# A change to a kernel

A Trainium2 kernel in Tile. Each change is traced through the code before it is run; then its result is given, and at the end why.

## The inputs

From the reference program:

~~~python
kernel_name = 'mk_seq_postln_d1_jaxref_r4_0c7530'
_drawn_inputs = setup_inputs
def setup_inputs(seed: int=0):
    np.random.seed(seed)
    _w = jnp.asarray
    def _L0_attn_setup():
        import jax, jax.numpy as jnp
        import numpy as np
        B, T, D = (1, 1024, 256)
        H, KD, VD = (16, 64, 64)
        MIN_THETA, MAX_THETA = (1.0, 10000.0)
        def _sin_cos(t, d, dtype):
            half = d // 2
            p = jnp.arange(half, dtype=dtype) / (half - 1)
            thetas = MIN_THETA * (MAX_THETA / MIN_THETA) ** p
            pos = jnp.arange(t, dtype=dtype)[:, None] / thetas[None, :]
            return (jnp.sin(pos), jnp.cos(pos))
        def _rope(x, sin, cos):
            d = x.shape[-1] // 2
            x_hi, x_lo = (x[..., :d], x[..., d:])
            y_lo = x_lo * cos + x_hi * sin
            y_hi = x_hi * cos - x_lo * sin
            return jnp.concatenate([y_lo, y_hi], axis=-1)
        key = jax.random.key(seed)
        k0, k1, k2 = jax.random.split(key, 3)
        x = jax.random.normal(k0, (B, T, D), dtype=jnp.float32)
        W_in = jax.random.normal(k1, ((2 * KD + VD) * H, D), dtype=jnp.float32) * 0.02
        b_in = jnp.zeros(((2 * KD + VD) * H,), dtype=jnp.float32)
        W_out = jax.random.normal(k2, (D, H * VD), dtype=jnp.float32) * 0.02
        b_out = jnp.zeros((D,), dtype=jnp.float32)
        return {'x': x, 'W_in': W_in, 'b_in': b_in, 'W_out': W_out, 'b_out': b_out}
    _L0_attn_in = _L0_attn_setup()
    def _L0_ffn_setup():
        import jax, jax.numpy as jnp
        import numpy as np
        N_EXPERTS = 16
        TOP_K = int(N_EXPERTS * 0.2)
        EPS = 1e-12
        key = jax.random.key(seed)
        ks = jax.random.split(key, 6)
        B, T, D, H, E = (4, 256, 256, 512, N_EXPERTS)
        x = jax.random.normal(ks[0], (B, T, D), dtype=jnp.float32)
        gate = jax.random.normal(ks[1], (D, E), dtype=jnp.float32)
        W1 = jax.random.normal(ks[2], (E, D, H), dtype=jnp.float32) * (1.0 / np.sqrt(D))
        b1 = jax.random.normal(ks[3], (E, H), dtype=jnp.float32) * 0.02
        W2 = jax.random.normal(ks[4], (E, H, D), dtype=jnp.float32) * (1.0 / np.sqrt(H))
        b2 = jax.random.normal(ks[5], (E, D), dtype=jnp.float32) * 0.02
        return {'x': x, 'gate': gate, 'W1': W1, 'b1': b1, 'W2': W2, 'b2': b2}
    _L0_ffn_in = _L0_ffn_setup()
    _d = {'L0_attn_x': _L0_attn_in['x'], 'L0_attn_W_in': _L0_attn_in['W_in'], 'L0_attn_b_in': _L0_attn_in['b_in'], 'L0_attn_W_out': _L0_attn_in['W_out'], 'L0_attn_b_out': _L0_attn_in['b_out'], 'L0_ffn_gate': _L0_ffn_in['gate'], 'L0_ffn_W1': _L0_ffn_in['W1'], 'L0_ffn_b1': _L0_ffn_in['b1'], 'L0_ffn_W2': _L0_ffn_in['W2'], 'L0_ffn_b2': _L0_ffn_in['b2']}
    _x0 = _d['L0_attn_x']
    _d['L0_attn_x'] = jax.random.normal(jax.random.fold_in(jax.random.key(seed), 1), (4, 1024, 256), dtype=_x0.dtype)
    del _x0
    return _d
def setup_inputs(seed=0):
    import zlib
    import numpy as np
    out = dict(_drawn_inputs(seed))
    spreads = {'L0_attn_b_in': (0.0, 0.1), 'L0_attn_b_out': (0.0, 0.1)}
    factors = {'L0_ffn_b1': 5.124, 'L0_ffn_b2': 3.541}
    for name, (base, spread) in spreads.items():
        noise = np.random.default_rng([zlib.crc32(name.encode()), seed]).standard_normal(out[name].shape)
        drawn = base * np.exp(spread * noise) if base else spread * noise
        out[name] = jnp.asarray(drawn.astype(out[name].dtype))
    for name, factor in factors.items():
        out[name] = (out[name] * factor).astype(out[name].dtype)
    return out
~~~

## The kernel

This version passes the check below. Parts that the changes do not touch are left out, as marked.

~~~python
from contextlib import ExitStack
import numpy as np
import concourse.bass as bass
import concourse.tile as tile
from concourse import mybir
from concourse._compat import with_exitstack
from concourse.bass import ds, ts
from concourse.masks import make_causal_mask, make_identity
FP = mybir.dt.float32
I32 = mybir.dt.int32
AF = mybir.ActivationFunctionType
ALU = mybir.AluOpType
AX = mybir.AxisListType
PSUM = bass.MemoryType.PSUM
NO_SYNC = mybir.DependencyInfo(mybir.DependencyClass.NoSync, mybir.DependencyReason.DATA)
P = 128
B, T, D = 4, 1024, 256
H, KD = 16, 64
NP = H // 2
HF = H * KD
DC = D // P
TC = T // P
NG = T // 512
NT = B * T
E, TOPK, FF = 16, 3, 512
FC = FF // P
NTC = NT // P
NTB = NT // 512
LN_EPS = 1e-5
GATE_EPS = 1e-12
BIG = 1e30
S_BITS = 8
S = 1 << S_BITS
SH = S // P
NTILE = (TOPK * NT + E * (S - 1)) // S
NUSUAL = TOPK * NT // S + E // 2
REG = NT // S
NBLK = E * REG + 1
# ... lines 39 to 43 left out
WROW = B2_AT + D
SCALE = -0.125
def layernorm(nc, pool, acc, c0, n, eps_t):
    stats = pool.tile([P, n, 6], FP, tag=f"ln_stats{n}")
    mv = pool.tile([P, n, 2], FP, tag=f"ln_mv{n}")
# ... lines 49 to 52 left out
    std = pool.tile([P, n], FP, tag=f"ln_std{n}")
    nc.scalar.activation(std, mv[:, :, 1], AF.Sqrt, bias=eps_t)
    rstd = pool.tile([P, n], FP, tag=f"ln_rstd{n}")
# ... lines 56 to 64 left out
):
    nc = tc.nc
    with ExitStack() as ctx:
        def pool(name, bufs, **kw):
            return ctx.enter_context(tc.tile_pool(name=name, bufs=bufs, **kw))
        xp = pool("a_x", 3)
# ... lines 71 to 73 left out
        qkp = pool("a_qk", 2)
# ... lines 75 to 79 left out
        yp = pool("a_y", 2)
# ... lines 81 to 87 left out
        def load_x(b, g):
            xts[b, g] = xp.tile([P, DC, 512], FP, tag="xT", name="xT")
            return nc.sync.dma_start(out=xts[b, g], in_=xT_v[b, :, :, ts(g, 512)])
        def load_acc(b):
            accs[b] = ap_.tile([P, TC, D], FP, tag="acc", name="acc")
            late(nc.sync.dma_start(out=accs[b], in_=x_v[b]))
        wqk, wv, wo = {}, {}, {}
        def load_qk(n):
            wqk[n] = wp.tile([P, DC, 2, P], FP, tag="wqk", name="wqk")
            return nc.sync.dma_start(out=wqk[n], in_=w_qk[n % NP])
        def load_v(n):
            wv[n] = wp.tile([P, DC, 2 * P], FP, tag="wv", name="wv")
            return nc.sync.dma_start(out=wv[n], in_=w_v[n % NP // 2])
        def load_o(n):
            wo[n] = wop.tile([P, D], FP, tag="wo", name="wo")
            return nc.sync.dma_start(out=wo[n], in_=w_outT[ts(n % NP, P)])
        load_x(0, 0)
        load_qk(0)
        load_x(0, 1)
        bqk = cp.tile([P, 2, NP], FP, tag="bqk")
        bv = cp.tile([P, NP], FP, tag="bv")
        cos = rp.tile([P, T], FP, tag="cos")
        sin = rp.tile([P, T], FP, tag="sin")
# ... lines 111 to 115 left out
        mask = cp.tile([P, 512], FP, tag="mask")
        nc.gpsimd.memset(mask[:, : 512 - P], 0.0)
        make_causal_mask(nc, mask[:, 512 - P :], BIG / SCALE)
        bo = cp.tile([P, D], FP, tag="bo")
        def load_rest():
            late(nc.sync.dma_start(out=bv, in_=b_v))
            late(nc.sync.dma_start(out=bo, in_=b_out.partition_broadcast(P)))
            load_acc(0)
        def load_router():
            router.start(late)
            for d in (x_b, *sums):
                late(nc.sync.dma_start(
                    out=d[NT:].rearrange("(p h) d -> p (h d)", p=P), in_=zero
                ))
        def residual(b, h):
            a = accs[b][:, ts(h, TC // 2), :]
            after(nc.gpsimd.tensor_tensor(
                a, a, bo.unsqueeze(1).to_broadcast([P, TC // 2, D]), ALU.add,
            ), "divide")
        def normalise(b, small):
            layernorm(nc, small, accs[b], 0, TC, eps_t)
            for d in ([x_a] if b < B - 1 else []) + [x_b, sums[0]]:
                nc.sync.dma_start(
                    out=d[ds(b * T, T)].rearrange("(c p) d -> p c d", p=P), in_=accs[b]
                )
            late(nc.sync.dma_start(
                out=sums[1][ds(b * T, T)].rearrange("(p c) d -> p (c d)", p=P)
                .rearrange("p (k n) -> p k n", n=512),
                in_=zero.unsqueeze(1).to_broadcast([P, T * D // (P * 512), 512]),
            ))
        rot = {}
        raws, swps = {}, {}
        def project(n, i, g):
            b, p = divmod(n, NP)
            if i == 0:
                half = rot[n, 0, g] = qkp.tile([P, 512], FP, tag=f"rotq{g}", name="rotq")
                part = raw = qkp.tile([P, 512], FP, tag="rawq", name="rawq", bufs=1)
                whole = True
            else:
                whole = (n, 1) in rot
                if not whole:
                    rot[n, 1] = qkp.tile([P, T], FP, tag="rotk", name="rotk")
                    raws[n] = qkp.tile([P, T], FP, tag="rawk", name="rawk", bufs=1)
                half, raw = rot[n, 1][:, ts(g, 512)], raws[n]
                part = raw[:, ts(g, 512)]
            ps = ps_s.tile([P, 512], FP, tag="s", name="pp")
            for c in range(DC):
                nc.tensor.matmul(
                    ps, lhsT=wqk[n][:, c, i, :], rhs=xts[b, g][:, c, :],
                    start=(c == 0), stop=(c == DC - 1),
                )
            bias = bqk[:, i, p : p + 1]
            nc.scalar.activation(part, ps, AF.Identity, bias=bias)
            m = nc.vector.scalar_tensor_tensor(
                half, ps, bias, sin[:, ts(g, 512)], ALU.add, ALU.mult
            )
            if n:
                after(m, "inverse")
            if whole:
                if i == 0:
                    swp = swps[n, 0, g] = qkp.tile([P, 512], FP, tag="swq", name="swq")
                else:
                    swp = swps[n, 1] = qkp.tile([P, T], FP, tag="swk", name="swk", bufs=1)
                for r in range(4):
                    nc.sync.dma_start(out=swp[ts(r, 32), :], in_=raw[ts(r ^ 1, 32), :])
        def rotate(n, i, g=None):
            key = (n, i) if i else (n, i, g)
            swp, res = swps.pop(key), rot[key]
            eng = nc.vector if n == 0 and i else nc.gpsimd
            first = eng.tensor_tensor(
                swp, swp, cos if i else cos[:, ts(g, 512)], ALU.mult
            )
            if "divide" in order:
                after(first, "divide")
            eng.tensor_tensor(res, res, swp, ALU.add)
        def values(n, cc):
            b = n // NP
            v = vp.tile([P, 2, 2, P], FP, tag="v", name="v")
            ps = ps_s.tile([P, 2, 2 * P], FP, tag="s", name="vv")
            for u in range(2):
                for c in range(DC):
                    nc.tensor.matmul(
                        ps[:, u, :],
                        lhsT=xts[b, cc // 2][:, c, ts(cc % 2 * 2 + u, P)], rhs=wv[n][:, c, :],
                        start=(c == 0), stop=(c == DC - 1),
                    )
            nc.scalar.copy(v.rearrange("p i u d -> p u i d"), ps.rearrange("p u (i d) -> p u i d", i=2))
            if n // 2 not in vds:
                vds[n // 2] = v_d.tile([NG, 2, 32, 2, 4, 2 * P], FP, tag="v_d", name="v_d")
            for i in range(2):
                nc.sync.dma_start(
                    out=vds[n // 2][cc // 2, i, :, cc % 2].rearrange("q k d -> k q d"),
                    in_=v[:, i],
                )
        vds, vrs = {}, {}
        def spread(n, g):
            vr = vrs[n, g] = vrp.tile([P, 16, P], FP, tag=f"v{g}", name="vr")
            for a in range(4):
                late(nc.sync.dma_start(out=vr[ts(a, 32)], in_=vds[n // 2][g, n % 2].rearrange("q c k d -> q (c k d)")))
        probs = {}
        def scores(n, qcs):
            k = rot[n, 1]
            parts = []
            for hh in range(2):
                pr = pp.tile([P, T], FP, tag="p", name="p")
                at = 0
                for qc in qcs:
                    probs[n, qc, hh] = pr[:, ds(at, (qc + 1) * P)]
                    at += (qc + 1) * P
            for qc in qcs:
                w = (qc + 1) * P
                for k0 in range(0, w, 512):
                    n_k = min(512, w - k0)
                    for hh in range(2):
                        if qcs == (1, 0) and qc == 0:
                            s = parts[hh][4][:, 2 * P :]
                        else:
                            s = ps_s.tile([P, 512], FP, tag="s", name="s")
                        parts.append((qc, hh, k0, n_k, s))
                        nc.tensor.matmul(
                            s[:, :n_k], lhsT=rot[n, 0, qc // 4][ts(hh, KD), ts(qc % 4, P)],
                            rhs=k[ts(hh, KD), ds(k0, n_k)], start=True, stop=True,
                        )
            nmax, ends = {}, []
            for qc, hh, k0, n_k, s in parts:
                last = k0 + n_k == (qc + 1) * P
                m = sp.tile([P, 1], FP, tag=f"nmax{hh}", name="nmax")
                order["scores"] = nc.vector.tensor_tensor_reduce(
                    out=probs[n, qc, hh][:, ds(k0, n_k)], in0=s[:, :n_k],
                    in1=mask[:, 512 - n_k :] if last else zero[:, :n_k], scale=SCALE,
                    scalar=3e38 if k0 == 0 else nmax[qc, hh],
                    op0=ALU.add, op1=ALU.min, accum_out=m,
                )
                nmax[qc, hh] = m
                if last:
                    pr = probs[n, qc, hh]
                    if hh == 0:
                        rsum = sp.tile([P, 2], FP, tag="rsum", name="rsum")
                        ends.append((qc, rsum))
                    nc.scalar.activation(
                        pr, pr, AF.Exp, bias=m, scale=-1.0, accum_out=rsum[:, hh : hh + 1]
                    )
            return ends
        order = {}
        def after(i, kind):
            tc.add_manual_dep(i.ins, order[kind].ins.name, NO_SYNC, reason="issue order")
            return i
        def divide(n, ends, kind):
            for qc, rsum in ends:
                rinv = sp.tile([P, 2], FP, tag="rinv", name="rinv")
                order["inverse"] = after(nc.vector.reciprocal(rinv, rsum), kind)
                for hh in range(2):
                    pr = probs[n, qc, hh]
                    order["divide"] = router.behind = nc.gpsimd.tensor_scalar(
                        pr, pr, rinv[:, hh : hh + 1], 1.0, ALU.mult, ALU.mult
                    )
        turned = {}
        def turn(n, i, hh, kind):
            if n not in turned:
                turned[n] = (
                    tp.tile([P, 2, 4, 29, 32], FP, tag="first", name="t_first"),
                    tp.tile([P, 2, 4, 13, 32], FP, tag="last", name="t_last"),
                )
            pr = probs.pop((n, i, hh))
            for h, (t, step) in enumerate(zip(turned[n], (7, 3))):
                n_j = min(4, i + 1 - 4 * h)
                if n_j <= 0:
                    continue
                order["turn"] = router.on_dve = after(nc.vector.transpose(
                    t[:, hh, :, ds(i - 4 * h, n_j, step=step), :],
                    pr[:, ds(512 * h, n_j * P)].rearrange("p (j u q) -> p u j q", u=4, q=32),
                ), kind)
        st = {}
        def product(n, j):
            if j == TC - 1:
                st[n] = [ps_y.tile([P, 512], FP, tag="y", name="y_ps") for _ in range(4)]
            h, jh = divmod(j, 4)
            t = turned[n][h]
            at = jh * (8 - 4 * h)
            for u in range(4):
                for hh in range(2):
                    for a in range(4):
                        if j == TC - 1 and a < u:
                            continue
                        nc.tensor.matmul(
                            st[n][a][ts(hh, KD), ds(32 * j, 32 * (TC - j))],
                            lhsT=vrs[n, h][ts(a, 32), jh // 2 * 8 + 2 * u + jh % 2, ts(hh, KD)],
                            rhs=t[ts(a, 32), hh, u, ds(at, TC - j), :],
                            start=(j == TC - 1 and u == 0), stop=(j == 0 and u == 3),
                            skip_group_check=True,
                        )
        def close(n):
            p = n % NP
            yT = yp.tile([P, TC, 4, 32], FP, tag="yT")
            for a, y in enumerate(st.pop(n)):
                nc.scalar.activation(
                    yT[:, :, a, :], y[:, : 2 * P].rearrange("p (i q) -> p i q", q=32),
                    AF.Identity, bias=bv[:, p : p + 1],
                )
            st[n] = yT.rearrange("p i a q -> p (i a q)")
        def out(n, h):
            ps = ps_s.tile([P, 2, D], FP, tag="s", name="oo")
            for v in range(2):
                nc.tensor.matmul(
                    ps[:, v, :], lhsT=st[n][:, ts(2 * h + v, P)], rhs=wo[n],
                    start=True, stop=True,
                )
            return accs[n // NP][:, ds(2 * h, 2), :], ps
        chunks = [(7,), (6,), (5,), (4,), (3, 2), (1, 0)]
        n_slots = len(chunks)
        n_pairs = B * NP
        for i, g in ((1, 0), (1, 1), (0, 1), (0, 0)):
            project(0, i, g)
        rotate(0, 1)
        rotate(0, 0, 1)
        for cc in (2, 3):
            values(0, cc)
        load_rest()
        plan = {}
        first = []
        def one_of(n):
            return 0 <= n < n_pairs
        with tc.manual_schedule(engines={mybir.EngineType.PE}):
            for n in range(n_pairs + 2):
                b, p = divmod(n, NP)
                if n == 2:
                    load_router()
                for k in range(n_slots):
                    m, js = (n - 1, ((4,), (3, 2), (1, 0))[k]) if k < 3 else (n, (10 - k,))
                    ends = scores(n, chunks[k]) if one_of(n) else []
                    if one_of(m):
                        for j in js:
                            product(m, j)
                        if k == 2:
                            close(m)
                    part = None
                    if k in (0, 3, 4, 5) and one_of(n - 1 - (k == 0)):
                        part = out(n - 1 - (k == 0), (k - 3) % 4 if k else 3)
                    m, kk = divmod(n * n_slots + k - 2, n_slots)
                    last = "scores"
                    for hh in range(2):
                        if one_of(m):
                            for qc in chunks[kk]:
                                turn(m, qc, hh, last)
                            last = "turn"
                        if hh == 0 and part:
                            a, ps = part
                            order["sum"] = after(nc.vector.tensor_tensor(a, ps, a, ALU.add), last)
                            last = "sum"
                    divide(n, ends, last)
                    if k == 0 and one_of(n + 2) and n % 2 == 0:
                        late(load_v(n + 2))
                    if k == 1 and one_of(n):
                        late(load_o(n))
                        spread(n, 1)
                    if k == 4 and one_of(n):
                        spread(n, 0)
                    if k == 5 and one_of(n + 2):
                        late(load_qk(n + 2))
                    if one_of(n + 1):
                        if k < 4:
                            project(n + 1, *((1, 0), (1, 1), (0, 1), (0, 0))[k])
                        if k == 2:
                            rotate(n + 1, 1)
                        elif k == 4:
                            rotate(n + 1, 0, 1)
                    if k == 0 and one_of(n):
                        rotate(n, 0, 0)
                    m = n + 2 - n % 2
                    if k in (4, 5) and one_of(m):
                        values(m, 2 * (n % 2) + k - 4)
                    if k in (1, 2) and n == 0:
                        values(0, k - 1)
                    if k in (0, 4):
                        if n < 2 and k == 4 * (1 - n):
                            residual(0, n)
                        if p == NP - 1 and b + 1 < B:
                            residual(b + 1, k // 4)
                    for go in plan.pop((n, k), []):
                        go()
                    if k == 1 and p == 1 and 0 < b < B:
                        normalise(b - 1, sp)
                        steps, place, scatters = router.batch(
                            b - 1, accs[b - 1], ps_s, "s", ps_s, "s"
                        )
                        for i, go in enumerate(steps):
                            plan[n + i // 2, (3, 5, 1, 3)[i]] = [go]
                        plan[n + 2, 3] = [place]
                        for i in range(6):
                            plan[n + 3 + i // 2, 1 + i % 2 * 2] = scatters[4 * i : 4 * i + 4]
                        if b == B - 1:
                            plan[n + 6, 1] = [lambda: first.extend(router.first_list())]
                            plan[n + 6, 3] = [
                                lambda: first[1](router.on_dve), lambda: first[2](ps_s, "s")
                            ]
                if b + 1 < B:
# ... lines 412 to 415 left out
                    if p == 6:
                        late(load_x(b + 1, 1))
            assert not plan
        return first[0], accs[B - 1], lambda small: normalise(B - 1, small)
class Router:
    def __init__(self, tc, ctx, ident, given, table):
        self.tc, self.nc = tc, tc.nc
        self.ident, self.given, self.table = ident, given, table
        self.kp = ctx.enter_context(tc.tile_pool(name="r_keep", bufs=1))
        self.rp = ctx.enter_context(tc.tile_pool(name="r_tmp", bufs=1))
    def start(self, late):
        nc = self.nc
        def const(name, shape, pool=self.kp):
            a = self.given[name]
            t = pool.tile(shape, FP, tag=name, name=name)
            late(nc.sync.dma_start(out=t, in_=a.partition_broadcast(P) if len(a.shape) == 1 else a))
            return t
        c = self.consts = {
            "dump": const("dump", [P, S], self.rp),
# ... lines 435 to 441 left out
        self.gate_sb = self.kp.tile([P, DC, E], FP, tag="gate", name="gate_sb")
# ... lines 443 to 445 left out
        c["ones"] = self.kp.tile([P, P], FP, tag="ones", name="ones")
        nc.vector.memset(c["ones"], 1.0)
        c["base_blk"] = self.kp.tile([P, E], FP, tag="base_blk", name="base_blk")
        nc.vector.tensor_scalar_mul(c["base_blk"], c["base"], 1.0 / S)
        self.at = self.kp.tile([P, E], FP, tag="at", name="at")
        nc.vector.tensor_copy(self.at, c["base"])
        self.zeros = self.kp.tile([P, E * TC], FP, tag="zeros", name="zeros")
        nc.vector.memset(self.zeros, 0.0)
        rows = self.rp.tile([P, S, 2], FP, tag="rows", name="blank")
# ... lines 455 to 461 left out
    def batch(self, b, acc, ps_t, t_tag, ps_p, p_tag):
        nc, rp, kp, tc = self.nc, self.rp, self.kp, self.tc
        full = [P, TC, E]
        lg = rp.tile(full, FP, tag="lg", name="lg")
        st = {}
        def bc(t):
            return t.unsqueeze(2).to_broadcast(full)
        def turn(tb):
            t = rp.tile([P, DC, 512], FP, tag="x2T", name="x2T")
            for c in range(DC):
                ps = ps_t.tile([P, 512], FP, tag=t_tag, name="x2_ps")
                for u in range(4):
                    nc.tensor.transpose(ps[:, ts(u, P)], acc[:, tb * 4 + u, ts(c, P)], self.ident)
                if c % 2:
                    nc.vector.tensor_copy(t[:, c, :], ps)
                else:
                    nc.scalar.copy(t[:, c, :], ps)
            st["x2T"] = t
        def logits(tb):
            ps = ps_p.tile([P, 4, E], FP, tag=p_tag, name="lg_ps")
            for u in range(4):
                for c in range(DC):
                    nc.tensor.matmul(
                        ps[:, u, :], lhsT=st["x2T"][:, c, ts(u, P)], rhs=self.gate_sb[:, c, :],
                        start=(c == 0), stop=(c == DC - 1),
                    )
            nc.vector.tensor_copy(lg[:, ts(tb, 4), :], ps)
            if tb == 1:
                choose()
        def choose():
            m = rp.tile([P, TC], FP, tag="m", name="m")
            nc.vector.tensor_reduce(m, lg, AX.X, ALU.max)
            nc.vector.tensor_tensor(lg, lg, bc(m), ALU.subtract)
            pr = rp.tile(full, FP, tag="pr", name="pr")
            nc.scalar.activation(pr, lg, AF.Exp)
            s = rp.tile([P, TC], FP, tag="s", name="s")
# ... lines 498 to 500 left out
            gr = rp.tile([P, TOPK, TC], FP, tag="gr", name="gr")
            tmp = rp.tile(full, FP, tag="tmp", name="tmp")
            picks = rp.tile(full, FP, tag="picks", name="picks")
            hots = []
            rank_b = self.consts["rank"].unsqueeze(1).to_broadcast(full)
            for r in range(TOPK):
                hot = rp.tile(full, FP, tag=f"hot{r}", name=f"hot{r}")
# ... lines 508 to 525 left out
            pair = rp.tile([P, TOPK, TC, 2], FP, tag="pair", name="pair", bufs=2)
# ... lines 527 to 534 left out
        def place():
            ps = ps_p.tile([P, 2, TC, E], FP, tag=p_tag, name="cnt_ps")
# ... lines 537 to 540 left out
            tot = rp.tile([P, E, TC], FP, tag="tot", name="tot")
            nc.vector.tensor_copy(tot, ps[:, 1, :, :].rearrange("p c e -> p e c"))
            slot = rp.tile(full, FP, tag="slot", name="slot")
            nc.vector.tensor_copy(slot, ps[:, 0, :, :])
            upto = rp.tile([P, E, TC], FP, tag="upto", name="upto")
# ... lines 546 to 550 left out
            shift = rp.tile([P, E], FP, tag="shift", name="shift")
# ... lines 552 to 557 left out
            slots = rp.tile([P, TOPK, TC], I32, tag="slots", name="slots")
# ... lines 559 to 563 left out
        def scatter(c, r):
# ... lines 565 to 573 left out
            tc.add_manual_dep(
# ... lines 575 to 578 left out
        ], place, [lambda c=c, r=r: scatter(c, r) for c in range(TC) for r in range(TOPK)]
    def count(self):
        cnt = self.rp.tile([P, E], FP, tag="cnt", name="cnt")
        self.nc.vector.tensor_tensor(cnt, self.at, self.consts["base"], ALU.subtract)
        return cnt
    def blocks(self, cnt, tag):
        nc = self.nc
        i = self.rp.tile([P, E], I32, tag="int", name="int")
        nc.vector.tensor_copy(i, cnt)
        nc.vector.tensor_scalar(
            i, i, S_BITS, S_BITS, ALU.logical_shift_right, ALU.logical_shift_left
        )
        out = self.kp.tile([P, E], FP, tag=tag, name=tag)
        nc.vector.tensor_copy(out, i)
        nc.vector.tensor_scalar_mul(out, out, 1.0 / S)
        return out
    def upto(self, n, tag):
        nc = self.nc
        incl = self.kp.tile([P, E], FP, tag=tag + "i", name=tag + "i")
        nc.vector.tensor_tensor_scan(incl, n, self.zeros[:, :E], 0.0, ALU.add, ALU.add)
        excl = self.kp.tile([P, E], FP, tag=tag + "e", name=tag + "e")
        nc.vector.tensor_tensor(excl, incl, n, ALU.subtract)
        return incl, excl
    def tiles(self, k, n_tiles, first, n, incl, excl):
        nc, rp, kp = self.nc, self.rp, self.kp
        step = rp.tile([P, E], FP, tag="step", name="step")
# ... lines 605 to 607 left out
        rise = rp.tile([P, E], FP, tag="rise", name="rise")
# ... lines 609 to 612 left out
        past = rp.tile([P, E], FP, tag="past", name="past")
        nc.vector.tensor_scalar(past, incl, self.consts["part"], 1.0, ALU.is_le, ALU.mult)
        nc.vector.tensor_tensor(past, past, rise, ALU.mult)
        blk = rp.tile([P, 1], FP, tag="blk", name="blk")
        nc.vector.tensor_reduce(blk, past, AX.X, ALU.add)
        nc.vector.tensor_tensor(blk, blk, step[:, 0:1], ALU.add)
        nc.vector.tensor_tensor(blk, blk, self.consts["part"], ALU.add)
        nc.vector.tensor_scalar_min(blk, blk, float(NBLK - 1))
        idx = rp.tile([P, 1], I32, tag="idx", name="idx")
        nc.vector.tensor_copy(idx, blk)
        np_ = -(-n_tiles // 32) * 32
        rows = rp.tile([P, S, 2], FP, tag="rows", name="rows")
# ... lines 625 to 629 left out
        self.tc.add_manual_dep(i.ins, self.behind.ins.name, NO_SYNC, reason="issue order")
        le = rp.tile([P, NL2, E], FP, tag="le", name="le")[:, :n_tiles, :]
# ... lines 632 to 635 left out
        et = rp.tile([P, NL2], FP, tag="et", name="et")[:, :n_tiles]
        nc.vector.tensor_reduce(et, le, AX.X, ALU.add)
        nc.vector.tensor_scalar_min(et, et, float(E - 1))
        expert = kp.tile([P, n_tiles], I32, tag=f"expert{k}", name=f"expert{k}")
        nc.vector.tensor_copy(expert, et)
        plain = rp.tile([P, 2, S], FP, tag="plain", name="plain")
        ids = kp.tile([P, SH, n_tiles], I32, tag=f"ids{k}", name=f"ids{k}")
        gates = kp.tile([P, SH, n_tiles], FP, tag=f"gates{k}", name=f"gates{k}")
        def part(behind):
            i = nc.vector.tensor_copy(plain[:np_], rows[:np_].rearrange("p q j -> p j q"))
            self.tc.add_manual_dep(i.ins, behind.ins.name, NO_SYNC, reason="issue order")
        def turn(ps_pool, tag):
            ps = ps_pool.tile([P, 2, SH, np_], FP, tag=tag, name="ids_ps")
            for j in range(2):
                for h in range(SH):
                    nc.tensor.transpose(
                        ps[:, j, h, :], plain[:np_, j, ts(h, P)], self.ident[:np_, :np_]
                    )
            nc.vector.tensor_copy(ids, ps[:, 0, :, :n_tiles])
            nc.vector.tensor_copy(gates, ps[:, 1, :, :n_tiles])
        return (expert, ids, gates), part, turn
    def first_list(self):
        full = self.blocks(self.count(), "full")
        incl, excl = self.upto(full, "f")
        out = self.tiles(0, NL1, None, full, incl, excl)
        done = self.kp.tile([P, E], FP, tag="done", name="done")
        self.nc.vector.tensor_scalar(done, excl, -1.0, float(NL1), ALU.mult, ALU.add)
        self.nc.vector.tensor_scalar_max(done, done, 0.0)
        self.nc.vector.tensor_tensor(done, done, full, ALU.min)
        self.done = done
        return out
    def second_list(self):
        nc = self.nc
        cnt = self.count()
        nc.vector.tensor_scalar_add(cnt, cnt, float(S - 1))
        n = self.blocks(cnt, "rest")
        nc.vector.tensor_tensor(n, n, self.done, ALU.subtract)
        incl, excl = self.upto(n, "r")
        self.used = self.kp.tile([P, 1], I32, tag="used", name="used")
        nc.vector.tensor_copy(self.used, incl[:, E - 1 : E])
        return self.tiles(1, NL2, self.done, n, incl, excl)
def moe(tc, router, first, last_norm, acc, ident, eps_t, wall, x_a, x_b, sums, out):
    nc = tc.nc
    with ExitStack() as ctx:
        def pool(name, bufs, **kw):
            return ctx.enter_context(
                tc.tile_pool(name=name, bufs=bufs, reuse_waits="tile", **kw)
            )
        xp = pool("m_x", 6)
        wp = pool("m_w", 5)
        xgp = pool("m_xg", 2)
        hp = pool("m_h", 2)
        yp = pool("m_y", 6)
        op = pool("m_out", NTC // 4)
        sp = pool("m_small", 3)
        ps_t = pool("ps_t", 2, space=PSUM)
        ps_h = pool("ps_h", 3, space=PSUM)
        ps_o = pool("ps_o", 2, space=PSUM)
        ps_r = pool("ps_r", 1, space=PSUM)
        wall_v = wall.rearrange("(e p) r -> e p r", p=P)
        st = {}
        lists = [first, None]
        def of(t):
            return (lists[0], t) if t < NL1 else (lists[1], t - NL1)
        def behind(i):
            tc.add_manual_dep(i.ins, router.behind.ins.name, NO_SYNC, reason="issue order")
            return i
        def load(t):
            (expert, ids, _), i = of(t)
            w = wp.tile([P, WROW], FP, tag="w", name="w")
            e = nc.sync.value_load(expert[0:1, i : i + 1], min_val=0, max_val=E - 1)
            nc.sync.dma_start(out=w, in_=wall_v[ds(e, 1)].rearrange("o p r -> (o p) r"))
            x = xp.tile([P, SH, D], FP, tag="x", name="x")
            for h in range(SH):
                router.behind = behind(nc.gpsimd.indirect_dma_start(
                    out=x[:, h, :], out_offset=None, in_=x_a if t < NL1 else x_b,
                    in_offset=bass.IndirectOffsetOnAxis(ap=ids[:, h, i : i + 1], axis=0),
                ))
            st[t] = [w, x]
        def turn(t):
            x = st[t][1]
            ps = ps_t.tile([P, DC, S], FP, tag="t")
            for c in range(DC):
                for h in range(SH):
                    nc.tensor.transpose(ps[:, c, ts(h, P)], x[:, h, ts(c, P)], ident)
            xg = xgp.tile([P, DC, S], FP, tag="xg")
            nc.vector.tensor_copy(xg, ps)
            st[t].append(xg)
        def hidden(t):
            w, _, xg = st[t]
            hid = hp.tile([P, FC, S], FP, tag="hid")
            for f0 in range(0, FC, 2):
                ps = ps_h.tile([P, 2, S], FP, tag="h")
                for f in range(f0, f0 + 2):
                    for c in range(DC):
                        nc.tensor.matmul(
                            ps[:, f - f0, :], lhsT=w[:, ds(c * FF + f * P, P)], rhs=xg[:, c, :],
                            start=(c == 0), stop=(c == DC - 1),
                        )
                for f in range(f0, f0 + 2):
                    nc.scalar.activation(
                        hid[:, f, :], ps[:, f - f0, :], AF.Relu, bias=w[:, ds(B1_AT + f, 1)]
                    )
            st[t].append(hid)
        def expert_out(t):
            w, _, _, hid = st.pop(t)
            (_, ids, gates), i = of(t)
            ps = ps_o.tile([P, SH, D], FP, tag="o")
            for h in range(SH):
                for f in range(FC):
                    nc.tensor.matmul(
                        ps[:, h, :], lhsT=hid[:, f, ts(h, P)], rhs=w[:, ds(W2_AT + f * D, D)],
                        start=(f == 0), stop=(f == FC - 1),
                    )
            y = yp.tile([P, SH, D], FP, tag="y")
            nc.vector.tensor_tensor(
                y, ps, w[:, ds(B2_AT, D)].unsqueeze(1).to_broadcast([P, SH, D]), ALU.add
            )
            before = None
            for h in range(SH):
                router.on_dve = nc.vector.tensor_scalar(
                    y[:, h, :], y[:, h, :], gates[:, h, i : i + 1], 1.0, ALU.mult, ALU.mult
                )
            for h in range(SH):
                s = behind(nc.gpsimd.indirect_dma_start(
                    out=sums[t % 2], out_offset=bass.IndirectOffsetOnAxis(ap=ids[:, h, i : i + 1], axis=0),
                    in_=y[:, h, :], in_offset=None, compute_op=ALU.add,
                ))
                if before is not None:
                    tc.declare_no_dep(
                        s.ins, before.ins, reason="an expert has a token once: other rows"
                    )
                before = s
        steps, place, scatters = router.batch(B - 1, acc, ps_t, "t", ps_r, "r")
        side = {1: steps[:1], 2: steps[1:3], 3: steps[3:], 6: [place]}
        for i, go in enumerate(scatters):
            side.setdefault(7 + i // 4, []).append(go)
        later = []
        def second():
            lists[1], *go = router.second_list()
            later.extend(go)
        side[13] = [second]
        side[15] = [lambda: later[0](router.on_dve)]
        side[16] = [lambda: later[1](ps_r, "r")]
        def run(t0, t1, begun=lambda: None):
            with tc.manual_schedule(engines={mybir.EngineType.PE}):
                for t in range(t0, t0 + 4):
                    load(t)
                begun()
                turn(t0)
                for t in range(t0, t1):
                    if t + 4 < t1:
                        load(t + 4)
                    if t + 1 < t1:
                        turn(t + 1)
                    hidden(t)
                    if t > t0:
                        expert_out(t - 1)
                    for go in side.get(t, []):
                        go()
                expert_out(t1 - 1)
        run(0, NUSUAL, lambda: last_norm(sp))
        used = nc.values_load(router.used[0:1, 0:1], min_val=0, max_val=NL2)
        with tc.If(used > NUSUAL - NL1):
            run(NUSUAL, NTILE)
# ... lines 801 to 805 left out
        for k in range(n_k):
            r = op.tile([P, 4, D], FP, tag="r", name="res")
            nc.sync.dma_start(out=r, in_=sums_v[early][:, ts(k, 4), :])
            res.append(r)
        def statistics(k):
            more = op.tile([P, 4, D], FP, tag="more", name="more")
            nc.sync.dma_start(out=more, in_=sums_v[late][:, ts(k, 4), :])
            r = res[k]
            (nc.gpsimd if k % 2 else nc.vector).tensor_tensor(r, r, more, ALU.add)
            stats = sp.tile([P, 4, 6], FP, tag="o_stats", name="o_stats")
            mv = sp.tile([P, 4, 2], FP, tag="o_mv", name="o_mv")
# ... lines 817 to 820 left out
            rstd = sp.tile([P, 4], FP, tag="o_rstd", name="o_rstd")
            nc.scalar.activation(rstd, mv[:, :, 1], AF.Sqrt, bias=eps_t)
            rstds.append(rstd)
            mvs.append(mv)
        def scale(k):
            r, rstd, mv = res[k], rstds[k], mvs[k]
            nc.vector.reciprocal(rstd, rstd)
            off = sp.tile([P, 4], FP, tag="o_off", name="o_off")
            nc.vector.scalar_tensor_tensor(off, mv[:, :, 0], -1.0, rstd, ALU.mult, ALU.mult)
            for i in range(4):
                nc.scalar.activation(
                    r[:, i, :], r[:, i, :], AF.Identity,
                    bias=off[:, i : i + 1], scale=rstd[:, i : i + 1],
                )
            nc.sync.dma_start(out=out_v[:, ts(k, 4), :], in_=r)
# ... lines 836 to 845 left out
):
    nc = tc.nc
    cp = ctx.enter_context(tc.tile_pool(name="const", bufs=1))
    ap_ = ctx.enter_context(tc.tile_pool(name="acc", bufs=2))
    ident = cp.tile([P, P], FP, tag="ident")
    make_identity(nc, ident)
    eps_t = cp.tile([P, 1], FP, tag="eps")
    nc.vector.memset(eps_t, LN_EPS)
    zero = cp.tile([P, 512], FP, tag="zero")
    nc.gpsimd.memset(zero, 0.0)
    dp = ctx.enter_context(tc.tile_pool(name="dram", bufs=1, space=bass.MemoryType.DRAM))
    x_a = dp.tile([NT - T, D], FP, tag="x_a", name="x_a")
    x_b = dp.tile([NT + S, D], FP, tag="x_b", name="x_b")
    sums = [dp.tile([NT + S, D], FP, tag=f"sums{i}", name=f"sums{i}") for i in range(2)]
    table = dp.tile([NBLK * S, 2], FP, tag="table", name="table")
    v_d = ctx.enter_context(tc.tile_pool(name="v_dram", bufs=2, space=bass.MemoryType.DRAM))
# ... lines 862 to 865 left out
    router = Router(tc, ctx, ident, given, table)
# ... lines 867 to 871 left out
def rope_tables():
    half = KD // 2
    p = np.arange(half, dtype=np.float32) / np.float32(half - 1)
    thetas = np.float32(1.0) * np.float32(10000.0) ** p
    pos = np.arange(T, dtype=np.float32)[:, None] / thetas[None, :]
    sin, cos = np.sin(pos).T, np.cos(pos).T
    return (
        np.ascontiguousarray(np.concatenate([cos] * 4), dtype=np.float32),
        np.ascontiguousarray(np.concatenate([sin, -sin] * 2), dtype=np.float32),
    )
def expert_rows(w1, b1, w2, b2):
    rows = [
        w1.reshape(E, DC, P, FF).transpose(0, 2, 1, 3).reshape(E, P, DC * FF),
        w2.reshape(E, FC, P, D).transpose(0, 2, 1, 3).reshape(E, P, FC * D),
        b1.reshape(E, FC, P).transpose(0, 2, 1),
        np.broadcast_to(b2[:, None, :], (E, P, D)),
    ]
    return np.concatenate(rows, axis=2).reshape(E * P, WROW)
def kernel(**inputs):
# ... lines 891 to 919 left out
    for name, a in given.items():
        a = np.ascontiguousarray(a)
        arrays[f"in_{name}_dram"] = a
        args.append(
            nc.dram_tensor(f"in_{name}_dram", a.shape, mybir.dt.from_np(a.dtype), kind="ExternalInput").ap()
        )
    args.append(nc.dram_tensor("out_0_dram", (B, T, D), FP, kind="ExternalOutput").ap())
# ... lines 927 to 931 left out
~~~

## The check

Each version is built for the chip and then run in the instruction-level simulator with its race detector on. The run must end, and the outputs must be finite and agree with the reference within bounds. A version can fail by a data race, a semaphore race, a deadlock, NaN or inf, wrong values, a read of memory that it has not written, or a refusal by the build. The simulator fills memory that was never written with NaN and refuses most reads of bytes that still belong to an earlier tile. Tile gives a tile its slot at its first write; tiles of one tag take their slots in the order in which the code first writes them, while other ready work may be reordered; a deadlock over slots is found when the kernel is built.

## Change 1, to the kernel above

~~~diff
--- before.py
+++ after.py
@@ -149,7 +149,7 @@
             b, p = divmod(n, NP)
             if i == 0:
                 half = rot[n, 0, g] = qkp.tile([P, 512], FP, tag=f"rotq{g}", name="rotq")
-                part = raw = qkp.tile([P, 512], FP, tag="rawq", name="rawq", bufs=1)
+                part = raw = qkp.tile([P, 512], FP, tag="rawq", name="rawq")
                 whole = True
             else:
                 whole = (n, 1) in rot
@@ -213,7 +213,7 @@
             for a in range(4):
                 late(nc.sync.dma_start(out=vr[ts(a, 32)], in_=vds[n // 2][g, n % 2].rearrange("q c k d -> q (c k d)")))
         probs = {}
-        def scores(n, qcs):
+        def scores(n, qcs, kind=None):
             k = rot[n, 1]
             parts = []
             for hh in range(2):
@@ -240,13 +240,16 @@
             for qc, hh, k0, n_k, s in parts:
                 last = k0 + n_k == (qc + 1) * P
                 m = sp.tile([P, 1], FP, tag=f"nmax{hh}", name="nmax")
-                order["scores"] = nc.vector.tensor_tensor_reduce(
+                i = nc.vector.tensor_tensor_reduce(
                     out=probs[n, qc, hh][:, ds(k0, n_k)], in0=s[:, :n_k],
                     in1=mask[:, 512 - n_k :] if last else zero[:, :n_k], scale=SCALE,
                     scalar=3e38 if k0 == 0 else nmax[qc, hh],
                     op0=ALU.add, op1=ALU.min, accum_out=m,
                 )
                 nmax[qc, hh] = m
+                if kind:
+                    after(i, kind)
+                order["scores"] = i
                 if last:
                     pr = probs[n, qc, hh]
                     if hh == 0:
@@ -270,21 +273,17 @@
                         pr, pr, rinv[:, hh : hh + 1], 1.0, ALU.mult, ALU.mult
                     )
         turned = {}
-        def turn(n, i, hh, kind):
+        def turn(n, i, hh, h, kind):
             if n not in turned:
                 turned[n] = (
                     tp.tile([P, 2, 4, 29, 32], FP, tag="first", name="t_first"),
                     tp.tile([P, 2, 4, 13, 32], FP, tag="last", name="t_last"),
                 )
-            pr = probs.pop((n, i, hh))
-            for h, (t, step) in enumerate(zip(turned[n], (7, 3))):
-                n_j = min(4, i + 1 - 4 * h)
-                if n_j <= 0:
-                    continue
-                order["turn"] = router.on_dve = after(nc.vector.transpose(
-                    t[:, hh, :, ds(i - 4 * h, n_j, step=step), :],
-                    pr[:, ds(512 * h, n_j * P)].rearrange("p (j u q) -> p u j q", u=4, q=32),
-                ), kind)
+            n_j = min(4, i + 1 - 4 * h)
+            order["turn"] = router.on_dve = after(nc.vector.transpose(
+                turned[n][h][:, hh, :, ds(i - 4 * h, n_j, step=7 - 4 * h), :],
+                probs[n, i, hh][:, ds(512 * h, n_j * P)].rearrange("p (j u q) -> p u j q", u=4, q=32),
+            ), kind)
         st = {}
         def product(n, j):
             if j == TC - 1:
@@ -341,24 +340,29 @@
                 if n == 2:
                     load_router()
                 for k in range(n_slots):
-                    m, js = (n - 1, ((4,), (3, 2), (1, 0))[k]) if k < 3 else (n, (10 - k,))
-                    ends = scores(n, chunks[k]) if one_of(n) else []
-                    if one_of(m):
-                        for j in js:
-                            product(m, j)
+                    here, before = one_of(n), one_of(n - 1)
+                    part, ends = None, []
+                    if k == 2 and before:
+                        product(n - 1, 1)
+                    if here:
+                        ends = scores(n, chunks[k])
+                    if k < 3 and before:
+                        product(n - 1, (4, 2, 0)[k])
                         if k == 2:
-                            close(m)
-                    part = None
+                            close(n - 1)
+                    if k >= 3 and here:
+                        product(n, 10 - k)
                     if k in (0, 3, 4, 5) and one_of(n - 1 - (k == 0)):
                         part = out(n - 1 - (k == 0), (k - 3) % 4 if k else 3)
                     m, kk = divmod(n * n_slots + k - 2, n_slots)
+                    rows = [(qc, h) for h in (1, 0) for qc in chunks[kk] if qc >= 4 * h]
                     last = "scores"
-                    for hh in range(2):
+                    for i, (qc, h) in enumerate(rows):
                         if one_of(m):
-                            for qc in chunks[kk]:
-                                turn(m, qc, hh, last)
-                            last = "turn"
-                        if hh == 0 and part:
+                            for hh in range(2):
+                                turn(m, qc, hh, h, last)
+                                last = "turn"
+                        if i == 0 and part:
                             a, ps = part
                             order["sum"] = after(nc.vector.tensor_tensor(a, ps, a, ALU.add), last)
                             last = "sum"
@@ -373,17 +377,19 @@
                     if k == 5 and one_of(n + 2):
                         late(load_qk(n + 2))
                     if one_of(n + 1):
-                        if k < 4:
-                            project(n + 1, *((1, 0), (1, 1), (0, 1), (0, 0))[k])
+                        if k in (0, 1, 2, 5):
+                            project(n + 1, int(k < 2), int(k in (1, 2)))
                         if k == 2:
                             rotate(n + 1, 1)
                         elif k == 4:
                             rotate(n + 1, 0, 1)
                     if k == 0 and one_of(n):
                         rotate(n, 0, 0)
+                    if k == 0 and before:
+                        product(n - 1, 3)
                     m = n + 2 - n % 2
-                    if k in (4, 5) and one_of(m):
-                        values(m, 2 * (n % 2) + k - 4)
+                    if k in (3, 4) and one_of(m):
+                        values(m, 2 * (n % 2) + k - 3)
                     if k in (1, 2) and n == 0:
                         values(0, k - 1)
                     if k in (0, 4):
@@ -681,11 +687,11 @@
             return ctx.enter_context(
                 tc.tile_pool(name=name, bufs=bufs, reuse_waits="tile", **kw)
             )
-        xp = pool("m_x", 6)
+        xp = pool("m_x", 8)
         wp = pool("m_w", 5)
         xgp = pool("m_xg", 2)
         hp = pool("m_h", 2)
-        yp = pool("m_y", 6)
+        yp = pool("m_y", 8)
         op = pool("m_out", NTC // 4)
         sp = pool("m_small", 3)
         ps_t = pool("ps_t", 2, space=PSUM)
@@ -701,19 +707,22 @@
             tc.add_manual_dep(i.ins, router.behind.ins.name, NO_SYNC, reason="issue order")
             return i
         def load(t):
-            (expert, ids, _), i = of(t)
+            (expert, _, _), i = of(t)
             w = wp.tile([P, WROW], FP, tag="w", name="w")
             e = nc.sync.value_load(expert[0:1, i : i + 1], min_val=0, max_val=E - 1)
             nc.sync.dma_start(out=w, in_=wall_v[ds(e, 1)].rearrange("o p r -> (o p) r"))
+            st[t] += [w]
+        def gather(t):
+            (_, ids, _), i = of(t)
             x = xp.tile([P, SH, D], FP, tag="x", name="x")
             for h in range(SH):
                 router.behind = behind(nc.gpsimd.indirect_dma_start(
                     out=x[:, h, :], out_offset=None, in_=x_a if t < NL1 else x_b,
                     in_offset=bass.IndirectOffsetOnAxis(ap=ids[:, h, i : i + 1], axis=0),
                 ))
-            st[t] = [w, x]
+            st[t] = [x]
         def turn(t):
-            x = st[t][1]
+            x = st[t][0]
             ps = ps_t.tile([P, DC, S], FP, tag="t")
             for c in range(DC):
                 for h in range(SH):
@@ -722,7 +731,7 @@
             nc.vector.tensor_copy(xg, ps)
             st[t].append(xg)
         def hidden(t):
-            w, _, xg = st[t]
+            _, w, xg = st[t]
             hid = hp.tile([P, FC, S], FP, tag="hid")
             for f0 in range(0, FC, 2):
                 ps = ps_h.tile([P, 2, S], FP, tag="h")
@@ -738,7 +747,7 @@
                     )
             st[t].append(hid)
         def expert_out(t):
-            w, _, _, hid = st.pop(t)
+            _, w, _, hid = st.pop(t)
             (_, ids, gates), i = of(t)
             ps = ps_o.tile([P, SH, D], FP, tag="o")
             for h in range(SH):
@@ -767,32 +776,35 @@
                     )
                 before = s
         steps, place, scatters = router.batch(B - 1, acc, ps_t, "t", ps_r, "r")
-        side = {1: steps[:1], 2: steps[1:3], 3: steps[3:], 6: [place]}
+        side = {1: steps[:1], 2: steps[1:3], 3: steps[3:], 5: [place]}
         for i, go in enumerate(scatters):
-            side.setdefault(7 + i // 4, []).append(go)
+            side.setdefault(6 + i // 8, []).append(go)
         later = []
         def second():
             lists[1], *go = router.second_list()
             later.extend(go)
-        side[13] = [second]
-        side[15] = [lambda: later[0](router.on_dve)]
-        side[16] = [lambda: later[1](ps_r, "r")]
+        side[9] = [second]
+        side[14] = [lambda: later[0](router.on_dve), lambda: later[1](ps_r, "r")]
         def run(t0, t1, begun=lambda: None):
             with tc.manual_schedule(engines={mybir.EngineType.PE}):
-                for t in range(t0, t0 + 4):
-                    load(t)
+                for t in range(t0, t0 + 6):
+                    gather(t)
+                    if t < t0 + 4:
+                        load(t)
                 begun()
                 turn(t0)
                 for t in range(t0, t1):
                     if t + 4 < t1:
                         load(t + 4)
+                    if t + 6 < t1:
+                        gather(t + 6)
                     if t + 1 < t1:
                         turn(t + 1)
                     hidden(t)
+                    for go in side.get(t, []):
+                        go()
                     if t > t0:
                         expert_out(t - 1)
-                    for go in side.get(t, []):
-                        go()
                 expert_out(t1 - 1)
         run(0, NUSUAL, lambda: last_norm(sp))
         used = nc.values_load(router.used[0:1, 0:1], min_val=0, max_val=NL2)
~~~

### Trace

1. Hunks in order.
- `rawq` loses `bufs=1` and takes `qkp`'s 2.
- `scores` gains `kind=None`; the reduce goes through a local `i`.
- `turn` takes `h`, does one transpose per call, and reads `probs[...]` without a pop.
- The slot loop: `product` calls are split and moved; `rows` orders the transposes; the `sum` sits after the first row.
- `project` slots become 0, 1, 2, 5; `values` slots become 3, 4; `product(n - 1, 3)` closes slot 0.
- `m_x` and `m_y` go from 6 to 8 buffers.
- `load` is split into `load` and `gather`; the layout of `st[t]` changes.
- The `side` table is earlier, and side work runs before `expert_out(t - 1)`.

2. `rawq`: does a second slot change a reader? `project` writes `part = raw` and the swap DMAs read that same `raw`, so it is only one more [128,512] fp32, 2048 bytes. The pool sizes around it are left out, so the attention total cannot be formed.

3. `scores`: every call is `scores(n, chunks[k])`, so `kind` stays None and no edge is added. `order["scores"] = i` names the same reduce as before.

4. `turn` geometry. For h=0 the step is 7-0=7, for h=1 it is 7-4=3, as in the old pairs. qc=7, h=1: n_j=min(4,4)=4, start 3, indices 3,6,9,12 of 13. qc=7, h=0: start 7, indices 7,14,21,28 of 29. qc=2, h=0: n_j=3, indices 2,9,16. The filter `qc >= 4 * h` stands in for `n_j <= 0`: chunk (3,2) gives only (3,0),(2,0). All blocks are still written. Keys of `probs` carry n, so leaving them in the dictionary confuses nothing.

5. Does every `product` read written blocks? `product(n, j)` reads `ds(at, TC - j)`: for j=3, at=24, indices 24..28, which are i+7*3 for i=3..7. So it needs qc≥j. Transposes fall at lag 2: slot 2 qc7, slot 3 qc6, slot 4 qc5, slot 5 qc4, next slot 0 qc3,2, next slot 1 qc1,0. Products: 7 at slot 3, 6 at 4, 5 at 5, 4 at next 0, 3 at the end of next 0, 2 at 1, 1 and 0 at 2. The close one is 3: it comes below the `rows` loop of the same slot, which has already traced `turn(m, 3, hh, 0, ...)`. The others have a slot's distance.

6. Accumulation: order is 7,6,5,4,3,2,1,0, so `start=(j == TC - 1 and u == 0)` is first and `stop` last. `close(n - 1)` follows product 0 at slot 2; the next `st[n]` opens at slot 3. The y banks are not shared by two open groups. `out(n - 1, 0)` at slot 3 finds the closed `yT`.

7. Can the tensor queue and the vector queue wait on each other? Slot 0: product 3 waits on `turn` of qc3, which follows slot 0's reduces, whose scores are earlier on the tensor queue. Slot 2: product 1 moves before the scores and needs only slot 1's transposes. If `tp` has a single buffer, `turn(n,7)` waits for product(n-1,0); that waits on slot 2's scores and slot 1's transposes, and those scores need "s" slots freed by reduces placed ahead of the turn. No ring forms.

8. The `sum`: `i == 0` always occurs, since `rows` is never empty, including n=32 and 33 and the negative m case n=0 (divmod(-2,6) = (-1,4)). `part` is computed above it on the tensor queue. `last` becomes "sum" and later turns follow it. Closed.

9. `project`: k=0 gives (1,0), k=1 (1,1), k=2 (0,1), k=5 (0,0), all four. `rotate(n+1, 1)` at slot 2 has both key halves; `rotate(n+1, 0, 1)` at 4 has its swap; `rotate(n, 0, 0)` at next slot 0 has slot 5's swap, and `qc<4` scores are at slots 4 and 5. Two `swq` buffers suffice.

10. Is wqk[n+1] overwritten, as `load_qk(n + 2)` is traced before slot 5's `project(n + 1, 0, 0)`? With one `wp` buffer the load would have to wait for that read. But `wp`'s count is left out; if it is 2, wqk[n+2] takes wqk[n]'s slot, last read at (n-1, 5).

11. xT with 3 buffers: xts[1,1] takes the slot of xts[0,0] or xts[0,1], loaded at the end of n=6. The last reader, `project(7, 0, 0)` at n=6, k=5, precedes it in the code. Good.

12. `values` at 3, 4: for n=0, m=2, cc 0,1; n=1, m=2, cc 2,3. `load_v(2)` is at (0,0). At n=6 it reads xts[1,0], needed in that same n before too; the load sits in end-of-n code. `v_d` is a DRAM pool; vds[2] is first written at (2,3), in the code after vds[0]'s last read, `spread(1, 0)` at (1,4). `late` is partly unseen.

13. Expert state: gather sets [x], load adds w, turn xg, hidden hid. `hidden` unpacks `_, w, xg`; `expert_out` unpacks `_, w, _, hid`. Does `st[t] += [w]` find a list? Prologue gathers t0..t0+5, each before its load; load(t0+4) and (t0+5) use those; load(t0+6) at trip t0+2 uses gather at trip t0. NTILE = floor(16368/256) = 63 and NUSUAL = 56, so the second run has 7 tiles: gathers 56..61, then 62 at trip 56. In bounds.

14. Do early gathers outrun the second list? NL1 is left out. The passing code wrote ids1 at the end of trip 16, after load(20), so NL1 ≥ 21. Now gather(20) is at trip 14 before the side work, ids1 is written at the end of trip 14's side, and gather(21) is at trip 15. expert1 exists from trip 9; load(21) is at 17. The boundary holds exactly.

15. Side order: batch steps at 1,2,3, place 5, 24 scatters in 8s at 6,7,8, `second` at 9, part and turn at 14. The table read of `second` follows all writers in the code. Bodies of `scatter` and `tiles` are partly left out. On trip 14 `router.on_dve` comes from expert_out(12), already traced; the transposes do not depend on expert_out(13). gather(t+6) reuses x of t-2, whose `turn` is earlier.

16. Space in `moe`: m_out 65536, m_w about 46160, m_x 16384, m_y 16384, m_xg 4096, m_h 8192, accumulators 16384, constants about 2.6 KB, the router's printed tags roughly 20 KB. That is near 200 KB against about 213 KB (208 KiB usable, per the Trainium skill's SBUF page). Partly estimated, with roughly 10 KB over.

17. Weighing: no fault found. The riskiest new access is gather(21)'s read of `ids1`, closed by `side[14]` coming before trip 15; next is `product(n - 1, 3)`, closed by its place below the turns. Remaining doubt is the attention pools' space and unseen bodies. The forecast is that the check is met.

Verdict before the run: it passes the check (chance of passing: 84 in 100).

### Result

The version passed the check. It also gave the right result on a Trainium2 chip.

## Why change 1 passed

A near version deadlocked:

~~~text
DeadlockException: Deadlock detected!
Tile p_410 (needed by I-420, InstCustomDveAnt from kernel.py::243) is waiting for a slot of tag 'p' (without tag= or offset=, a tile's tag is its name) of pool 'a_p' (bufs=6); all of that tag's slots are held by p_251, p_308, p_309, p_362, p_363, p_409.
If the tiles on a line above must be live at the same time, raise bufs= for their tag or give some of them another tag.
  line 947, in kernel: with tile.TileContext(nc) as tc:
~~~

From that version to this one (the hunks that bear on the fault; 4 others are left out):

~~~diff
--- before.py
+++ after.py
@@ -325,5 +321,5 @@
                 )
             return accs[n // NP][:, ds(2 * h, 2), :], ps
-        chunks = [(7,), (6,), (5,), (4, 3), (2,), (1, 0)]
+        chunks = [(7,), (6,), (5,), (4,), (3, 2), (1, 0)]
         n_slots = len(chunks)
         n_pairs = B * NP
@@ -346,16 +342,9 @@
                 for k in range(n_slots):
                     here, before = one_of(n), one_of(n - 1)
-                    m, kk = divmod(n * n_slots + k - 2, n_slots)
-                    part, ends, last = None, [], "scores"
-                    def turns(hh, kind):
-                        if not one_of(m):
-                            return kind
-                        for qc in chunks[kk]:
-                            turn(m, qc, hh, kind)
-                        return "turn"
+                    part, ends = None, []
                     if k == 2 and before:
                         product(n - 1, 1)
                     if here:
-                        ends = scores(n, chunks[k][:1] if k == 3 else chunks[k])
+                        ends = scores(n, chunks[k])
                     if k < 3 and before:
                         product(n - 1, (4, 2, 0)[k])
@@ -366,15 +355,16 @@
                     if k in (0, 3, 4, 5) and one_of(n - 1 - (k == 0)):
                         part = out(n - 1 - (k == 0), (k - 3) % 4 if k else 3)
-                    last = turns(0, last)
-                    if k == 0 and before:
-                        product(n - 1, 3)
-                    if k == 3 and here:
-                        ends += scores(n, chunks[k][1:], last)
-                        last = "scores"
-                    if part:
-                        a, ps = part
-                        order["sum"] = after(nc.vector.tensor_tensor(a, ps, a, ALU.add), last)
-                        last = "sum"
-                    last = turns(1, last)
+                    m, kk = divmod(n * n_slots + k - 2, n_slots)
+                    rows = [(qc, h) for h in (1, 0) for qc in chunks[kk] if qc >= 4 * h]
+                    last = "scores"
+                    for i, (qc, h) in enumerate(rows):
+                        if one_of(m):
+                            for hh in range(2):
+                                turn(m, qc, hh, h, last)
+                                last = "turn"
+                        if i == 0 and part:
+                            a, ps = part
+                            order["sum"] = after(nc.vector.tensor_tensor(a, ps, a, ALU.add), last)
+                            last = "sum"
                     divide(n, ends, last)
                     if k == 0 and one_of(n + 2) and n % 2 == 0:
~~~

The tight place is tag `p`. Each `scores` call takes two tiles, one per head. A tile stays held until its `turn` calls, two slots later. With one call per slot, `ends = scores(n, chunks[k])`, slots k-2, k-1 and k hold 6 tiles, exactly the message's `bufs=6`. Slot k-3's pair was transposed in slot k-1, so two slots are free when slot k's reduces start.

The near version called `scores` twice at k = 3: `chunks[k][:1]`, which is (4,), and then `scores(n, chunks[k][1:], last)`, which is (3,). Before the second call only `turns(0, last)` had been placed, so only head 0 of chunk 6 was released, and `p_409` fits that slot. `p_410` then needed the slot of chunk 6's head 1, likely `p_251`. Its reader, `turns(1, last)`, is traced afterwards with edges behind the new scores or the sum placed after them, so neither could go first. The other holders fit chunks 5 and 4: `p_308`, `p_309`, `p_362`, `p_363`.

The rule comes from the message and the code's `after` edges: a tile's first write must not need a slot whose release is ordered behind that write. Chunk (3, 2) in one call packs 4P + 3P = 896 columns into the [P, T] tile, so it takes no extra pair.

The trace in hindsight. The forecast was right. Steps 5 and 14 carried most of it, on block indices 24..28 and on `ids1` being written in trip 14 before gather(21). One sentence of step 6 is too broad: "The y banks are not shared by two open groups" holds between pairs n - 1 and n, but within a pair the two heads keep groups open in the same bank, on partitions 0-63 and 64-127, which are different quadrants and so independent. Step 7 closed with "No ring forms" after treating only `s` and `tp`; it never counted tag `p`, where the near version broke, and step 4 noted the missing pop without counting live tiles. The buffer count of `p` was left out of the printed kernel. Steps 11, 12, 15 and 16 leaned partly on left-out lines or an estimate: `late`, the load of xts[1,0], the `scatter` and `tiles` bodies, and the router's space. The pass settles the open doubts about build space and these bodies for this version.

To carry over. When a change splits or moves calls that take tiles of one tag under manual order edges, count the live tiles at each first write and check that the release needed is not ordered behind that write.
